# A change to a kernel

A Trainium2 kernel in raw Bass. Each change is traced through the code before it is run; then its result is given, and at the end why.

## The reference

~~~python
import numpy as np
import jax
import jax.numpy as jnp
def _softmax(x, axis=-1):
    return jax.nn.softmax(x, axis=axis)
def _gelu(x):
    return jax.nn.gelu(x, approximate=True)
def _silu(x):
    return jax.nn.silu(x)
def _sigmoid(x):
    return jax.nn.sigmoid(x)
def _layernorm(x, axis=-1, eps=1e-05):
    m = jnp.mean(x, axis=axis, keepdims=True)
    v = jnp.var(x, axis=axis, keepdims=True)
    return (x - m) / jnp.sqrt(v + eps)
def _scatter_add(tgt, idx, src, axis=0):
    return tgt.at[idx].add(src)
def _segment_sum(src, seg, n):
    return jax.ops.segment_sum(src, seg, n)
kernel_name = 'mk_adj_resnorm_d1_adj_r2_4501f5'
def setup_inputs(seed: int=0):
    np.random.seed(seed)
    _w = jnp.asarray
    def _rec_inputs():
        import jax
        import jax.numpy as jnp
        _gk = jax.random.key(seed)
        x = -9.806e-05 + 1 * jax.random.normal(jax.random.fold_in(_gk, 1), (8192, 128), jnp.float32)
        _w = (1.0 + jnp.arange(8192, dtype=jnp.float32)) ** (-0.5)
        _w = _w / _w.mean()
        _pij = jnp.clip(0.00195312 * _w[:, None] * _w[None, :], 0.0, 1.0)
        _a = jax.random.uniform(jax.random.fold_in(_gk, 2), (8192, 8192)) < _pij
        _af = _a.astype(jnp.float32)
        adj = _af
        return (x, adj)
    x, adj = _rec_inputs()
    def _L0_gnn_setup():
        import jax, jax.numpy as jnp
        import numpy as np
        N, IN, H, C = (2048, 128, 4, 32)
        HC = H * C
        EDGE_P = 0.008
        def _linear_params(key, fan_in, fan_out, bias=True):
            k1, k2 = jax.random.split(key)
            lim = 1.0 / np.sqrt(fan_in)
            W = jax.random.uniform(k1, (fan_in, fan_out), jnp.float32, -lim, lim)
            if not bias:
                return W
            b = jax.random.uniform(k2, (fan_out,), jnp.float32, -lim, lim)
            return (W, b)
        def _transformer_conv(x, adj, Wq, bq, Wk, bk, Wv, bv, Ws, bs, Wb):
            n = x.shape[0]
            q = (x @ Wq + bq).reshape(n, H, C)
            k = (x @ Wk + bk).reshape(n, H, C)
            v = (x @ Wv + bv).reshape(n, H, C)
            attn = jnp.einsum('nhc,mhc->hnm', q, k) / np.float32(np.sqrt(C))
            mask = adj == 0.0
            neg = jnp.where(mask[None], -jnp.inf, attn)
            m = jnp.max(neg, axis=-1, keepdims=True)
            all_inf = jnp.isneginf(m)
            e = jnp.where(mask[None], 0.0, jnp.exp(neg - jnp.where(all_inf, 0.0, m)))
            denom = jnp.sum(e, axis=-1, keepdims=True)
            alpha = e / jnp.where(denom == 0.0, 1.0, denom)
            out = jnp.einsum('hnm,mhc->hnc', alpha, v)
            out = jnp.transpose(out, (1, 2, 0)).reshape(n, C * H)
            x_r = x @ Ws + bs
            beta = jax.nn.sigmoid(jnp.concatenate([out, x_r, out - x_r], axis=-1) @ Wb)
            return beta * x_r + (1.0 - beta) * out
        key = jax.random.key(seed)
        ks = jax.random.split(key, 7)
        x = jax.random.normal(ks[0], (N, IN), jnp.float32)
        adj = (jax.random.uniform(ks[1], (N, N)) < EDGE_P).astype(jnp.float32)
        Wq, bq = _linear_params(ks[2], IN, HC)
        Wk, bk = _linear_params(ks[3], IN, HC)
        Wv, bv = _linear_params(ks[4], IN, HC)
        Ws, bs = _linear_params(ks[5], IN, HC)
        Wb = _linear_params(ks[6], 3 * HC, 1, bias=False)
        return dict(x=x, adj=adj, Wq=Wq, bq=bq, Wk=Wk, bk=bk, Wv=Wv, bv=bv, Ws=Ws, bs=bs, Wb=Wb)
    _L0_gnn_all = _L0_gnn_setup()
    _L0_gnn_in = {k: v for k, v in _L0_gnn_all.items() if k in ('Wq', 'bq', 'Wk', 'bk', 'Wv', 'bv', 'Ws', 'bs', 'Wb')}
    del _L0_gnn_all
    return {'x': x, 'adj': adj, 'L0_gnn_Wq': _L0_gnn_in['Wq'], 'L0_gnn_bq': _L0_gnn_in['bq'], 'L0_gnn_Wk': _L0_gnn_in['Wk'], 'L0_gnn_bk': _L0_gnn_in['bk'], 'L0_gnn_Wv': _L0_gnn_in['Wv'], 'L0_gnn_bv': _L0_gnn_in['bv'], 'L0_gnn_Ws': _L0_gnn_in['Ws'], 'L0_gnn_bs': _L0_gnn_in['bs'], 'L0_gnn_Wb': _L0_gnn_in['Wb']}
def reference(x, adj, L0_gnn_Wq, L0_gnn_bq, L0_gnn_Wk, L0_gnn_bk, L0_gnn_Wv, L0_gnn_bv, L0_gnn_Ws, L0_gnn_bs, L0_gnn_Wb):
    import jax
    import jax.numpy as jnp
    def _L0_gnn_ref(x, adj, Wq, bq, Wk, bk, Wv, bv, Ws, bs, Wb):
        import jax, jax.numpy as jnp
        import numpy as np
        N, IN, H, C = (2048, 128, 4, 32)
        HC = H * C
        EDGE_P = 0.008
        def _linear_params(key, fan_in, fan_out, bias=True):
            k1, k2 = jax.random.split(key)
            lim = 1.0 / np.sqrt(fan_in)
            W = jax.random.uniform(k1, (fan_in, fan_out), jnp.float32, -lim, lim)
            if not bias:
                return W
            b = jax.random.uniform(k2, (fan_out,), jnp.float32, -lim, lim)
            return (W, b)
        def _transformer_conv(x, adj, Wq, bq, Wk, bk, Wv, bv, Ws, bs, Wb):
            n = x.shape[0]
            q = (x @ Wq + bq).reshape(n, H, C)
            k = (x @ Wk + bk).reshape(n, H, C)
            v = (x @ Wv + bv).reshape(n, H, C)
            attn = jnp.einsum('nhc,mhc->hnm', q, k) / np.float32(np.sqrt(C))
            mask = adj == 0.0
            neg = jnp.where(mask[None], -jnp.inf, attn)
            m = jnp.max(neg, axis=-1, keepdims=True)
            all_inf = jnp.isneginf(m)
            e = jnp.where(mask[None], 0.0, jnp.exp(neg - jnp.where(all_inf, 0.0, m)))
            denom = jnp.sum(e, axis=-1, keepdims=True)
            alpha = e / jnp.where(denom == 0.0, 1.0, denom)
            out = jnp.einsum('hnm,mhc->hnc', alpha, v)
            out = jnp.transpose(out, (1, 2, 0)).reshape(n, C * H)
            x_r = x @ Ws + bs
            beta = jax.nn.sigmoid(jnp.concatenate([out, x_r, out - x_r], axis=-1) @ Wb)
            return beta * x_r + (1.0 - beta) * out
        return _transformer_conv(x, adj, Wq, bq, Wk, bk, Wv, bv, Ws, bs, Wb)
    x = _layernorm(x + _L0_gnn_ref(x, adj, L0_gnn_Wq, L0_gnn_bq, L0_gnn_Wk, L0_gnn_bk, L0_gnn_Wv, L0_gnn_bv, L0_gnn_Ws, L0_gnn_bs, L0_gnn_Wb), axis=-1)
    return x
_drawn_inputs = setup_inputs
def setup_inputs(seed=0):
    import zlib
    import numpy as np
    out = dict(_drawn_inputs(seed))
    spreads = {}
    factors = {'L0_gnn_bq': 21.456, 'L0_gnn_bk': 64.0}
    for name, (base, spread) in spreads.items():
        noise = np.random.default_rng([zlib.crc32(name.encode()), seed]).standard_normal(out[name].shape)
        drawn = base * np.exp(spread * noise) if base else spread * noise
        out[name] = jnp.asarray(drawn.astype(out[name].dtype))
    for name, factor in factors.items():
        out[name] = (out[name] * factor).astype(out[name].dtype)
    return out
~~~

## The kernel

This version passes the check below. Parts that the changes do not touch are left out, as marked.

~~~python
import concourse.bass as bass
from concourse import mybir
from contextlib import ExitStack
F32 = mybir.dt.float32
BF16 = mybir.dt.bfloat16
U32 = mybir.dt.uint32
I32 = mybir.dt.int32
ALU = mybir.AluOpType
ACT = mybir.ActivationFunctionType
AX = mybir.AxisListType.X
P = 128
N = 8192
D = 128
H, C = 4, 32
T = N // P
# ... lines 16 to 22 left out
PARTS = 4
PART = N // PARTS
ADJ_RING = PARTS + 1
SLABS = 16
WORD = N // SLABS
SLABS_A_PART = SLABS // PARTS
LEVELS = 3
CODE = 512
BASE = 127 * CODE
# ... lines 32 to 34 left out
WINDOWS = [[2, 3], [4, 5, 6, 7]] + [list(range(t, t + 8)) for t in range(8, T, 8)]
WINDOW = 8
SCAN_FROM = WINDOWS[1][0]
# ... lines 38 to 59 left out
    50: (11, 11, 10, 10, 10, 10, 10, 10), 51: (10, 10, 9, 9, 9, 9, 9, 9), 52: (9, 9, 9, 8, 8, 8, 8, 8),
    53: (8, 8, 8, 7, 7, 7, 7, 7), 54: (7, 7, 7, 6, 6, 6, 6, 6), 55: (6, 5, 5, 5, 5, 4, 4, 4),
    56: (19, 15, 14, 13, 13, 12, 12, 12), 57: (12, 11, 11, 11, 11, 11, 10, 10), 58: (10, 10, 10, 10, 10, 9, 9, 9),
    59: (9, 9, 9, 9, 9, 9, 8, 8), 60: (8, 8, 8, 8, 8, 8, 7, 7), 61: (7, 7, 7, 7, 7, 7, 7, 6),
    62: (6, 6, 6, 6, 6, 6, 6, 5), 63: (5, 5, 5, 4, 4, 4, 3, 3)}
SLOTS = [SLOTS_AT[t][0] for t in range(T)]
TOP = 80
LANES = 96
MAX_S = 24
KV_SLOTS = 60
FLIGHT = 6
O_RING = 3
RECS = 10
STAGES = 7
REC = 212
LIST_AT = D
NODE_AT = D + TOP
DEGREE_MAX = 1023
GATHER_US = 1.3
RUN = 12
SCAN_US = 15.0
# ... lines 81 to 87 left out
UNITS = [(p, c) for p in range(1, T) for c in range(n_chunks(p))]
UNIT_OF = {pc: k for k, pc in enumerate(UNITS)}
SIZES = [chunks(p)[c] for p, c in UNITS]
FOLD = 16
FOLDS = P // FOLD
FOLDED = {p: min(FOLDS, SLOTS_AT[p][0] - SLOTS_AT[p][1]) for p in (2, 4, 8, 16, 24, 40, 48)}
FOLD_AT = D + TOP + 1
FOLD_UNITS = {UNIT_OF[p, n_chunks(p) - 1]: i for i, p in enumerate(FOLDED)}
def folds(k):
    return FOLDED[UNITS[k][0]] if k in FOLD_UNITS else 0
def plain(k):
    return SIZES[k] - folds(k)
HELD = [plain(k) + (k in FOLD_UNITS) for k in range(len(UNITS))]
WINDOW_OF = {t: w for w, tiles in enumerate(WINDOWS) for t in tiles}
ORDER = [(k, s) for k in range(len(UNITS)) for s in range(HELD[k])]
ORDER_OF = {ks: i for i, ks in enumerate(ORDER)}
PAIR = 2
def lane_of(k, s):
    return ORDER_OF[k, s] // PAIR % 2
def lane_landed(k, s, lane):
    return 16 * sum(j % FLIGHT == k % FLIGHT and lane_of(j, i) == lane for j, i in ORDER[:ORDER_OF[k, s] + 1])
def half(k):
    return (HELD[k] + 1) // 2
def ring_plan():
    starts, free, pos = [], [], 0
    last = [0] * KV_SLOTS
    for k, s in enumerate(HELD):
        if pos + s > KV_SLOTS:
            pos = 0
        at_least = max(2 * (k + 1 - FLIGHT), 0)
        needs = [max([at_least] + last[pos:pos + i + 1]) for i in range(s)]
# ... lines 119 to 125 left out
def scan_plan():
    at, t, credit = {}, WINDOWS[1][0], 0.0
    for k, (p, c) in enumerate(UNITS):
        credit = min(credit + GATHER_US * (HELD[k] + (2 if c == 0 else 0)) / SCAN_US, 1.5)
# ... lines 130 to 136 left out
def batch_plan():
    batches = [[1]]
    for tiles in WINDOWS:
# ... lines 140 to 149 left out
def sort_plan():
    at = {}
    for b in BATCHES:
        if b[0] >= SCAN_FROM:
            for j, t in enumerate(b):
# ... lines 155 to 157 left out
KEYS_AT = {LISTED_AT[tiles[-1]]: w for w, tiles in enumerate(WINDOWS) if w > 0}
RANK_AT = {k + 1: w for k, w in KEYS_AT.items()}
PLACE_AT = {k + 2: w for k, w in KEYS_AT.items()}
def scatter_plan():
    at = {UNIT_OF[2, 0] - 1: 0}
    for k, w in KEYS_AT.items():
        last = UNIT_OF[WINDOWS[w][0], 0] - 1
        if w + 2 < len(WINDOWS):
            last = min(last, LISTED_AT[WINDOWS[w + 2][0]] - 1)
# ... lines 167 to 169 left out
def load_plan():
    at = {}
    scattered = {w: k for k, w in SCATTER_AT.items()}
    for p in range(WINDOWS[1][0], T):
# ... lines 174 to 178 left out
DCHUNKS = N // DKEYS
# ... lines 180 to 191 left out
PIECE_AT = piece_plan()
# ... lines 193 to 196 left out
def rows_with(p, s):
    return STEP * sum(n > s for n in SLOTS_AT[p]) if p in STEPPED else P
def steps_down(p):
    return [(STEP * (g + 1), SLOTS[p] - n) for g, n in enumerate(SLOTS_AT[p])][::-1]
def head_no(c, h):
    return H * c + h
def heads_begun(k):
    return sum(h is not None for u, (c, h) in PIECE_AT.items() if u < k)
def windows_ranked(k):
    return 1 + sum(u <= k for u in RANK_AT)
def multi_upto(p):
    return sum(n_chunks(v) > 1 for v in range(1, p + 1))
def first_slot(p, c):
    return sum(chunks(p)[:c])
def stores_of(b):
    return 16 * sum(g % STAGES == b for g in range(GROUPS))
def part_no(t, h):
    return PARTS * (t - 1) + h
def list_width(t):
    return max(LISTED[u] for u in WINDOWS[WINDOW_OF[t]]) if t > 1 else LISTED[1]
def rec_loads(p):
    return 16 * sum(1 + FOLDS * (u in FOLDED) for u in range(1, p + 1) if u % RECS == p % RECS)
def gnn_resnorm_kernel(nc, x, adj, Wq, bq, Wk, bk, Wv, bv, Ws, bs, Wb, x_cols, out):
    outer = ExitStack()
    with outer:
        kv_dram = nc.dram_tensor("kv_rows", (1 + N, 2 * D), F32, kind="Internal").ap()
        rec_dram = nc.dram_tensor("node_records", (N, REC), F32, kind="Internal").ap()
        late_dram = nc.dram_tensor("late_rows", (N, D), F32, kind="Internal").ap()
# ... lines 225 to 236 left out
        ones = keep("ones", [1, P], F32)
        sparse_tiles(nc, x, adj, Wq, bq, Wk, bk, Wv, bv, Ws, bs, Wb, kv_dram, x_cols, rec_dram, late_dram, ident, gate_w, eps_col, tile_list,
                     n_dense, n_late, w_all, b_row, bk_col, bq_col, ones, out)
def sparse_tiles(nc, x, adj, Wq, bq, Wk, bk, Wv, bv, Ws, bs, Wb, kv_dram, x_cols, rec_dram, late_dram, ident, gate_w, eps_col, tile_list,
                 n_dense, n_late, w_all, b_row, bk_col, bq_col, ones, out):
    ctx = ExitStack()
    with ctx:
        def sb(name, shape, dt):
            return ctx.enter_context(nc.sbuf_tensor("s_" + name, shape, dt))
        def bank(name, width=512):
            return ctx.enter_context(nc.psum_tensor("s_" + name, [P, width], F32))
        def sem(name):
            return ctx.enter_context(nc.semaphore("s_" + name))
# ... lines 250 to 284 left out
        adj_in = sb("adj_in", [P, ADJ_RING, PART], F32)
        mask = sb("mask", [P, 2, PART], BF16)
# ... lines 287 to 341 left out
        edges = sb("edges", [P, T, PARTS], F32)
# ... lines 343 to 364 left out
        empties = sb("empties", [P, T], F32)
# ... lines 366 to 389 left out
        places_ready = sem("places_ready")
        fold_ready = sem("fold_ready")
        fold_scored = sem("fold_scored")
        fold_gathered = sem("fold_gathered")
        fold_expd = sem("fold_expd")
        fold_spread = sem("fold_spread")
        bits_ready = sem("bits_ready")
# ... lines 397 to 403 stand in the diff
        part_packed = sem("part_packed")
        words_taken = sem("words_taken")
        words_checked = sem("words_checked")
        diag_ready = sem("diag_ready")
        keys_spread = sem("keys_spread")
        ranked = sem("ranked")
        spots_ready = sem("spots_ready")
        x_placed = [sem(f"x_placed{w}") for w in range(len(WINDOWS))]
        scattered = [sem(f"scattered{w}") for w in range(len(WINDOWS))]
        rec_loaded = [sem(f"rec_loaded{i}") for i in range(RECS)]
        gathered = [[sem(f"gathered{i}_{lane}") for lane in range(2)] for i in range(FLIGHT)]
        rows_turned = sem("rows_turned")
        xs_ready = sem("xs_ready")
        q_ready = sem("q_ready")
        r_copied = sem("r_copied")
        q_used = sem("q_used")
        shifted = sem("shifted")
        expd = sem("expd")
        weighted = sem("weighted")
        summed = sem("summed")
        below_ready = sem("below_ready")
# ... lines 425 to 473 left out
        l_turn = sem("l_turn")
        late_stored = sem("late_stored")
        x_stage = kv[:].rearrange("p s c -> p (s c)")
        xT = x_stage[:, 0:N]
        kv_stage = x_stage[:, 8192:8192 + STAGES * GROUP * 2 * D].rearrange("p (a j c) -> p a j c", a=STAGES, j=GROUP)
        rec_u = rec[:].bitcast(U32)
        rec_in_u = rec_in[:].bitcast(U32)
        steps = [(tiles, k, SLOTS[tiles[k]] - SLOTS[tiles[k + 1]]) for tiles in WINDOWS for k in range(len(tiles) - 1)]
        POOL_CONSTS = 27 + len(steps) + len(WINDOWS) + (T - 1) + (WINDOW - 1) + sum(len(steps_down(p)) for p in STEPPED)
        def need(eng, sem, value):
            if value > 0:
                eng.wait_ge(sem, value)
        def iterations(eng):
            eng.wait_ge(list_ready, 1)
            return eng.value_load(n_dense[0:1, 0:1], min_val=1, max_val=(T - 1) * (N // LKEYS) + 1)
        block = ctx.enter_context(nc.Block())
        @block.sync
        def _(sp):
            for k, w in enumerate((Wk, Wv)):
                sp.dma_start(w_all[:, k * D:(k + 1) * D], w).then_inc(kv_weights, 16)
            for k, b in enumerate((bk, bv)):
                sp.dma_start(b_row[0:1, k * D:(k + 1) * D], b.rearrange("(a c) -> a c", a=1)).then_inc(kv_weights, 16)
            for k in range(4):
                sp.dma_start(xT[:, k * N // 4:(k + 1) * N // 4], x_cols[:, k * N // 4:(k + 1) * N // 4]).then_inc(x_loaded[k], 16)
            for k, w in enumerate((Wq, Ws)):
                sp.dma_start(w_all[:, (2 + k) * D:(3 + k) * D], w).then_inc(weights_in, 16)
            for k, b in enumerate((bq, bs)):
# ... lines 501 to 505 left out
            sp.dma_start(d_x[:], x[0:P, :]).then_inc(d_rows_in, 16)
            def place_x(w):
                first, n = WINDOWS[w][0], len(WINDOWS[w])
                if w >= 2:
                    sp.wait_ge(scattered[w - 2], 16 * len(WINDOWS[w - 2]))
                sp.dma_start(rec[:, w % 2, 0:n, 0:D], x[first * P:(first + n) * P, :].rearrange("(j p) c -> p j c", p=P)
                             ).then_inc(x_placed[w], 16)
            def load_adj(q):
                t, h = 1 + q // PARTS, q % PARTS
                need(sp, masked, q - ADJ_RING + 1)
                sp.dma_start(adj_in[:, q % ADJ_RING], adj[t * P:(t + 1) * P, h * PART:(h + 1) * PART]
                             ).then_inc(adj_loaded[q % ADJ_RING], 16)
            def load_record(p):
                sp.wait_ge(scattered[WINDOW_OF[p]], 16 * len(WINDOWS[WINDOW_OF[p]]))
                need(sp, y_stored[p % RECS], 16 * ((p - 1) // RECS))
                if p not in FOLDED:
                    sp.dma_start(rec_in[:, p % RECS], rec_dram[p * P:(p + 1) * P, :]).then_inc(rec_loaded[p % RECS], 16)
                    return
                sp.dma_start(rec_in[:, p % RECS, 0:FOLD_AT], rec_dram[p * P:(p + 1) * P, 0:FOLD_AT]
                             ).then_inc(rec_loaded[p % RECS], 16)
                first = LIST_AT + SLOTS[p] - FOLDED[p]
# ... lines 527 to 533 left out
            def load_dense_rows(c):
                need(sp, d_summed, H * c)
                sp.dma_start(d_v[:], kv_dram[1 + c * DKEYS:1 + (c + 1) * DKEYS, D:2 * D].rearrange("(b p) c -> p b c", p=P)
                             ).then_inc(d_v_loaded, 16)
                sp.wait_ge(d_projected, c + 1)
                sp.dma_start(d_in[:], adj[0:P, c * DKEYS:(c + 1) * DKEYS]).then_inc(d_adj_loaded, 16)
            def fallback():
                n = iterations(sp)
                with sp.Fori(0, n) as i:
                    step = sp.snap(i + (N // LKEYS - 1))
                    place = sp.snap(step // (N // LKEYS))
                    col = sp.snap((step % (N // LKEYS)) * LKEYS)
                    tile = sp.value_load(tile_list[0:1, bass.ds(place, 1)], min_val=0, max_val=T - 1)
                    row = sp.snap(tile * P)
                    sp.dma_start(d_in[:, 0:LKEYS], adj[bass.ds(row, P), bass.ds(col, LKEYS)]).then_inc(l_loaded, 16)
# ... lines 549 to 551 left out
                    for b in range(LKEYS // P):
                        key = sp.snap(col + (1 + b * P))
                        sp.dma_start(d_v[:, b], kv_dram[bass.ds(key, P), D:2 * D]).then_inc(l_loaded, 16)
                    sp.wait_ge(l_y_ready, i + 1)
                    sp.dma_start(late_dram[bass.ds(row, P), :], d_kT[:, 0:D]).then_inc(l_stored, 16)
                    sp.wait_ge(l_stored, 16 * i + 16)
                    sp.sem_inc(l_turn, 1)
# ... lines 559 to 566 stand in the diff
                sp.wait_ge(kv_ready, 2 * (g + 1))
                sp.dma_start(kv_dram[row:row + GROUP * P, :].rearrange("(j p) c -> p j c", p=P),
                             kv_stage[:, g % STAGES]).then_inc(kv_stored[g % STAGES], 16)
            while q < PARTS * SCAN_FROM + ADJ_RING:
                load_adj(q)
                q += 1
            for p in WINDOWS[0]:
                load_record(p)
            place_x(2)
            for k in range(len(UNITS)):
                if k in SCATTER_AT and 2 < SCATTER_AT[k] + 2 < len(WINDOWS):
                    place_x(SCATTER_AT[k] + 2)
                if k - 1 in PIECE_AT and PIECE_AT[k - 1][1] is None:
# ... lines 580 to 582 left out
                if k + 2 in PIECE_AT and PIECE_AT[k + 2][1] is None:
# ... lines 584 to 588 left out
                if k in SCAN_AT:
                    while q < min(PARTS * (SCAN_AT[k] + 1) + ADJ_RING, PARTS * (T - 1)):
# ... lines 591 to 594 left out
            for r in range(RECS):
                sp.wait_ge(y_stored[r], 16 * sum(p % RECS == r for p in range(1, T)))
# ... lines 597 to 603 left out
        def _(pool):
            nc.gpsimd.memset(ident[:], 0.0).then_inc(consts, 1)
            nc.gpsimd.memset(ones[:], 1.0).then_inc(consts, 1)
# ... lines 607 to 621 left out
            nc.gpsimd.iota(node_key[:], pattern=[[-P, T]], base=N - 1, channel_multiplier=-1,
# ... lines 623 to 636 left out
            nc.gpsimd.memset(l_step[:], float(N // LKEYS - 1)).then_inc(consts, 1)
# ... lines 638 to 642 left out
            for tiles in WINDOWS:
# ... lines 644 to 647 left out
            for tiles, k, step in steps:
                nc.gpsimd.memset(slot_step[:, tiles[0]:tiles[-1] + 1, k:k + 1], float(step)).then_inc(consts, 1)
            for g in range(P // STEP):
                pool.wait_ge(consts, POOL_CONSTS - (P // STEP - g) * len(STEPPED))
                for p in STEPPED:
                    rows, n = steps_down(p)[g]
                    nc.gpsimd.memset(least_empty[0:rows, p:p + 1], float(n)).then_inc(consts, 1)
            pool.wait_ge(consts, POOL_CONSTS)
            last_node = pool.to_reg(N - 1)
            last_row = pool.to_reg(N)
            run = {"transfers": 0, "gathers": 0}
            def pause_before(n):
                if run["transfers"] + n > RUN and run["gathers"] > PAIR:
                    k, s = ORDER[(run["gathers"] - 1) // PAIR * PAIR - 1]
                    pool.wait_ge(gathered[k % FLIGHT][lane_of(k, s)], lane_landed(k, s, lane_of(k, s)))
                    run["transfers"] = 0
                run["transfers"] += n
            def scatter_records(w):
                pause_before(len(WINDOWS[w]))
                pool.wait_ge(x_placed[w], 16)
                pool.wait_ge(spots_ready, w + 1)
                for j, t in enumerate(WINDOWS[w]):
                    nc.gpsimd.indirect_dma_start(
                        out=rec_dram[:, :], out_offset=bass.IndirectOffsetOnAxis(ap=spot[:, t:t + 1], axis=0),
                        in_=rec[:, w % 2, j], in_offset=None,
                        bounds_check=last_node, oob_is_err=False).then_inc(scattered[w], 16)
            def store_rows(p):
                r = p % RECS
                pause_before(1)
                pool.wait_ge(y_ready, p)
                nc.gpsimd.indirect_dma_start(
                    out=out[:, :], out_offset=bass.IndirectOffsetOnAxis(ap=rec_in_u[:, r, NODE_AT:NODE_AT + 1], axis=0),
                    in_=y_out[:, r], in_offset=None,
# ... lines 681 to 687 stand in the diff
                    scatter_records(SCATTER_AT[k])
                if c == 0 and p > 1:
                    pool.wait_ge(rec_loaded[p % RECS], rec_loads(p))
                for s in range(HELD[k]):
                    if s == 0 or FREE[k][s] > FREE[k][s - 1]:
                        need(pool, summed, FREE[k][s])
                    if p == 1 and (first_slot(1, c) + s) % 8 == 0:
                        pool.wait_ge(first_listed, (first_slot(1, c) + s) // 8 + 1)
                    col, n = LIST_AT + first_slot(p, c) + s, rows_with(p, first_slot(p, c) + s)
                    if s == plain(k):
                        col, n = FOLD_AT, P
                    pause_before(1)
                    run["gathers"] += 1
                    nc.gpsimd.indirect_dma_start(
                        out=kv[0:n, START[k] + s], out_offset=None, in_=kv_dram[:, :],
                        in_offset=bass.IndirectOffsetOnAxis(ap=rec_in_u[0:n, p % RECS, col:col + 1], axis=0),
                        bounds_check=last_row, oob_is_err=False).then_inc(gathered[k % FLIGHT][lane_of(k, s)], 16)
                if c == n_chunks(p) - 1 and p > BEHIND:
                    store_rows(p - BEHIND)
            for p in range(T - BEHIND, T):
                store_rows(p)
        @block.tensor
        def _(pe):
            def project_kv(g):
                pe.wait_ge(x_loaded[g // 4], 16)
                for half in range(2):
# ... lines 714 to 718 left out
                                                w_all[:, 0:2 * D], start=True, stop=True)
                    last.then_inc(kv_summed, 1)
            def pack_part(t, h):
                w, k = ps_w[t % 2], part_no(t, h)
                if h == 0:
                    need(pe, words_checked, t - 2)
                    nc.tensor.matmul(w[:], place_w[:], place[:], start=True, stop=False)
                pe.wait_ge(masked, k + 1)
                for s in range(SLABS_A_PART):
                    slab = h * SLABS_A_PART + s
                    last = nc.tensor.matmul(w[:], bit_w[:, slab], mask[:, k % 2, s * WORD:(s + 1) * WORD],
                                            start=False, stop=(slab == SLABS - 1))
                last.then_inc(part_packed, 1)
            def pack_words(t):
                for h in range(PARTS):
                    pack_part(t, h)
            def spread_keys(w):
                n = len(WINDOWS[w])
                pe.wait_ge(diag_ready, w + 1)
# ... lines 738 to 748 left out
            def project_qr(p):
                pe.wait_ge(xs_ready, p)
                need(pe, q_used, p - 2)
                if p in FOLDED:
                    nc.tensor.matmul(fold_q[p % 2], ones[:], b_row[0:1, 2 * D:3 * D], start=True, stop=False)
                    nc.tensor.matmul(fold_q[p % 2], fold_xs[:], w_all[:, 2 * D:3 * D], start=False, stop=True)
                nc.tensor.matmul(ps_q[p % 2][:, 0:2 * D], ones[:], b_row[0:1, 2 * D:4 * D], start=True, stop=False)
# ... lines 756 to 767 left out
            def begin_piece(k):
# ... lines 769 to 771 left out
                if h is None:
# ... lines 773 to 800 left out
            def fallback():
                n = iterations(pe)
                with pe.Fori(0, n) as i:
# ... lines 804 to 807 left out
                    nc.tensor.matmul(ps_key[:, 512:512 + D], ones[:], b_row[0:1, 3 * D:4 * D], start=True, stop=False)
# ... lines 809 to 834 left out
            nc.tensor.matmul(ps_key[:, 0:2 * D], ones[:], b_row[0:1, 0:2 * D], start=True, stop=True).then_inc(bias_spread, 1)
# ... lines 836 to 844 left out
            nc.tensor.matmul(ps_x[:, 0:2 * D], ones[:], gw_row, start=True, stop=True).then_inc(gate_spread, 1)
# ... lines 846 to 851 left out
            nc.tensor.matmul(ps_key[:, P:2 * P], ones[:], b_row[0:1, 3 * D:4 * D], start=True, stop=False)
# ... lines 853 to 859 left out
            for k, (p, c) in enumerate(UNITS):
# ... lines 861 to 881 left out
                piece = k in PIECE_AT and PIECE_AT[k][1] is not None
# ... lines 883 to 895 left out
                if k == OVER_AT:
                    pe.wait_ge(over_ready, 1)
                    pe.wait_ge(ranked, len(WINDOWS))
# ... lines 899 to 903 left out
        def _(act):
            act.preload_act_table_set("natural_log_exp_and_others")
            def mask_part(t, h):
                q = part_no(t, h)
                act.wait_ge(adj_loaded[q % ADJ_RING], 16 * (q // ADJ_RING + 1))
                need(act, part_packed, q - 1)
                nc.scalar.activation(mask[:, q % 2], adj_in[:, q % ADJ_RING], ACT.Sign,
                                     accum_out=edges[:, t, h:h + 1]).then_inc(masked, 1)
            def check_words(t):
                act.wait_ge(words_taken, t)
                nc.scalar.activation(ps_w[t % 2][:], ps_w[t % 2][:], ACT.Sign, bias=floor_col[:],
                                     accum_out=not_below[:, t:t + 1]).then_inc(words_checked, 1)
            def mask_tile(t):
                for h in range(PARTS):
                    mask_part(t, h)
            def rank_window(w):
                n = len(WINDOWS[w])
                act.wait_ge(keys_spread, w + 1)
                for t in WINDOWS[w]:
                    act.drain()
                    last = nc.scalar.activation(signs[:, 0:n * P], ps_key[:, 0:n * P], ACT.Sign, bias=neg_key[:, t:t + 1],
                                                accum_out=ahead[:, t:t + 1])
# ... lines 926 to 936 left out
            def exp_chunk(k):
                p, w = UNITS[k][0], SIZES[k] * H
# ... lines 939 to 966 left out
            def exp_piece(k):
                c, h = PIECE_AT[k]
                act.wait_ge(d_shifted, head_no(c, h) + 1)
                nc.scalar.activation(d_e[:], ps_key[:], ACT.Exp, bias=d_shift[:, c, h:h + 1], scale=SCALE,
                                     accum_out=d_den[:, c, h:h + 1]).then_inc(d_expd, 1)
# ... lines 972 to 985 left out
            def fallback():
                n = iterations(act)
                with act.Fori(0, n) as i:
# ... lines 989 to 994 left out
                    for h in range(H):
                        last = nc.scalar.activation(d_e[:, h * LKEYS:(h + 1) * LKEYS], ps_key[:, h * LKEYS:(h + 1) * LKEYS],
                                                    ACT.Exp, bias=l_shift[:, h:h + 1], scale=SCALE,
                                                    accum_out=l_sum[:, h:h + 1])
                    last.then_inc(l_expd, 1)
                    act.wait_ge(l_turned, i + 1)
                    nc.scalar.copy(d_wT[:], ps_key[:]).then_inc(l_wT_ready, 1)
                    act.wait_ge(l_z_ready, i + 1)
                    nc.scalar.activation(d_ez[:], d_z[:], ACT.Exp, scale=-1.0).then_inc(l_ez_ready, 1)
                    act.wait_ge(l_var_ready, i + 1)
                    nc.scalar.activation(d_lnv[:], d_mv[:, 1:2], ACT.Ln, bias=eps_col[:])
                    act.drain()
                    nc.scalar.activation(d_rstd[:], d_lnv[:], ACT.Exp, scale=-0.5).then_inc(l_rstd_ready, 1)
            act.wait_ge(x_loaded[0], 16)
            for q in range(PARTS):
                act.dma_start(adj_in[:, q], adj[P:2 * P, q * PART:(q + 1) * PART]).then_inc(adj_loaded[q], 16)
            act.wait_ge(consts, 6)
            for s in range(SLABS):
                last = nc.scalar.mul(bit_w[:, s], ident[:], float(CODE << s))
            last.then_inc(bits_ready, 1)
            mask_tile(1)
            act.wait_ge(consts, 19)
            copy_xs(1)
            copy_r(1)
            act.wait_ge(d_q_summed, 1)
# ... lines 1020 to 1029 left out
            for k, (p, c) in enumerate(UNITS):
# ... lines 1031 to 1038 left out
                begun, ended = PIECE_AT.get(k), PIECE_AT.get(k - 1)
                if ended and ended[1] is not None:
                    copy_sums(k - 1)
                exp_chunk(k)
                if k and UNITS[k - 1][1] == 0 and UNITS[k - 1][0] > 1:
                    normalize(UNITS[k - 1][0] - 1)
# ... lines 1045 to 1047 left out
                if begun and begun[1] is None:
# ... lines 1049 to 1053 left out
                if begun and begun[1] is not None:
# ... lines 1055 to 1057 left out
                if begun and begun[1] is not None:
# ... lines 1059 to 1073 left out
            if UNITS[-1][1] == 0:
# ... lines 1075 to 1078 left out
        def _(dve):
            def score_fold(k):
                p, n = UNITS[k][0], folds(k)
# ... lines 1082 to 1084 left out
                nc.vector.tensor_reduce(fold_s[:], part.rearrange("p (h c) -> p h c", h=H), AX, ALU.add)
# ... lines 1086 to 1090 left out
            def weigh_fold(k):
# ... lines 1092 to 1097 left out
                nc.vector.tensor_reduce(fold_s[:], fold_x[:, 0:n * H].rearrange("p (g h) -> p h g", h=H), AX, ALU.add)
                dve.drain()
                v = kv[:, START[k] + plain(k), D:2 * D].rearrange("p (h c) -> p h c", h=H)
                return nc.vector.tensor_tensor(v, v, fold_s[:].unsqueeze(2).to_broadcast([P, H, C]), ALU.mult)
            def score_chunk(k):
                p, c = UNITS[k]
                r, b, s = p % 2, START[k], SIZES[k]
# ... lines 1105 to 1111 stand in the diff
                if k in FOLD_UNITS:
                    score_fold(k)
                m = plain(k)
                part = kv[:, b:b + m, 0:D]
                nc.vector.tensor_tensor(part, part, ps_q[r][:, 0:D].unsqueeze(1).to_broadcast([P, m, D]), ALU.mult)
                dve.drain()
                nc.vector.tensor_reduce(raw[:, 0:m * H].rearrange("p (s h) -> p s h", h=H), part.rearrange("p s (h c) -> p s h c", h=H), AX, ALU.add)
                if k in FOLD_UNITS:
                    dve.wait_ge(fold_gathered, FOLD_UNITS[k] + 1)
                    nc.vector.tensor_copy(raw[0:FOLD, m * H:s * H], fold_rows[:, 0:folds(k) * H])
# ... lines 1122 to 1124 left out
                nc.vector.scalar_tensor_tensor(
                    out=sc_sh, in0=empty[:, o:o + s].unsqueeze(2).to_broadcast([P, s, H]), scalar=MASKED,
                    in1=raw[:, 0:s * H].rearrange("p (s h) -> p s h", h=H), op0=ALU.mult, op1=ALU.add)
# ... lines 1128 to 1133 left out
            def weigh_chunk(k):
                p, c = UNITS[k]
# ... lines 1136 to 1144 left out
                last = nc.vector.tensor_reduce(dens[:, r, c], e[r][:, 0:s * H].rearrange("p (s h) -> p h s", h=H), AX,
                                               ALU.add)
                if c == n_chunks(p) - 1:
                    last.then_inc(q_used, 1)
            def take_words(t, begin=0, end=2 * N):
# ... lines 1150 to 1152 left out
                for step in range(begin, min(end, 2 * list_rounds(t) - 1)):
                    k = (step + 1) // 2
                    if step == 0:
                        dve.wait_ge(part_packed, part_no(t, PARTS - 1) + 1)
# ... lines 1157 to 1164 left out
            def decode_words(batch):
# ... lines 1166 to 1172 left out
                nc.vector.tensor_scalar(wlev[:, 0, 0:every], whigh[:, 0:every], 32768.0, None, ALU.add)
# ... lines 1174 to 1186 left out
                nc.vector.scalar_tensor_tensor(
                    out=cand[:, :, 0:every], in0=wexp[:, :, 0:every], scalar=float(CODE),
                    in1=wpos[:, 0:every].unsqueeze(1).to_broadcast([P, LEVELS, every]), op0=ALU.mult, op1=ALU.add)
# ... lines 1190 to 1195 left out
            def write_rows(slots, codes, first, end):
                return nc.vector.tensor_scalar(slots[..., LIST_AT + first:LIST_AT + end], codes[..., first:end],
                                               float(BASE - 1), float(BASE - 1), ALU.max, ALU.subtract)
# ... lines 1199 to 1208 left out
                        nc.vector.match_replace(all_cand, got[:, 8 * k:8 * k + 8], all_cand, 0.0)
                        dve.drain()
            def write_lists(batch):
                t, m, n = batch[0], len(batch), 8 * list_rounds(batch[0])
                w = WINDOW_OF[t]
                j, width = t - WINDOWS[w][0], list_width(t)
                slots = rec_u[:, w % 2, j:j + m]
# ... lines 1216 to 1222 stand in the diff
                nc.vector.tensor_scalar(spare[:, 0:m * n], top[:, 0:m * n], float(BASE), None, ALU.is_lt)
                dve.drain()
                nc.vector.tensor_reduce(unused[:, batch[0]:batch[-1] + 1],
                                        spare[:, 0:m * n].rearrange("p (t n) -> p t n", t=m), AX, ALU.add)
            def list_edges(t):
                decode_words([t])
                if t == 1:
# ... lines 1230 to 1236 left out
            def make_keys(w):
                tiles, n = slice(WINDOWS[w][0], WINDOWS[w][-1] + 1), len(WINDOWS[w])
                dve.drain()
                nc.vector.tensor_reduce(degree[:, tiles], edges[:, tiles], AX, ALU.add)
                dve.drain()
                nc.vector.tensor_scalar(key[:, tiles], degree[:, tiles], float(DEGREE_MAX), float(N), ALU.min, ALU.mult)
                dve.drain()
                nc.vector.tensor_tensor(key[:, tiles], key[:, tiles], node_key[:, tiles], ALU.add)
# ... lines 1245 to 1249 left out
            def find_spots(w):
                first, n = WINDOWS[w][0], len(WINDOWS[w])
# ... lines 1252 to 1254 left out
                nc.vector.tensor_scalar(rank[:, tiles], ahead[:, tiles], 0.5, 0.5 * (n * P - 1), ALU.mult, ALU.add)
                nc.vector.tensor_scalar(spot[:, tiles], ahead[:, tiles], 0.5, 0.5 * (n * P - 1) + first * P, ALU.mult,
                                        ALU.add).then_inc(spots_ready, 1)
# ... lines 1258 to 1264 left out
            def attend(p):
# ... lines 1266 to 1269 left out
                if n > 1:
# ... lines 1271 to 1278 left out
                    nc.vector.tensor_reduce(osum[:], parts[:, 0:n].rearrange("p n c -> p c n"), AX, ALU.add)
                    nc.vector.tensor_reduce(den[:], dtmp[:, 0:n].rearrange("p n h -> p h n"), AX, ALU.add)
# ... lines 1281 to 1290 left out
                nc.vector.tensor_tensor_reduce(out=junk, in0=o_r[:, o], in1=gate_w[:], scale=1.0, scalar=0.0,
                                               op0=ALU.mult, op1=ALU.add, accum_out=z[:, r:r + 1]).then_inc(z_ready, 1)
                nc.vector.tensor_tensor(diff[:], o_r[:, o, D:2 * D], o_r[:, o, 0:D], ALU.subtract)
                nc.vector.tensor_tensor(base[:], rec_in[:, p % RECS, 0:D], o_r[:, o, 0:D], ALU.add)
            def gate(p):
# ... lines 1296 to 1300 left out
                nc.vector.scalar_tensor_tensor(out=y[:, r], in0=diff[:], scalar=beta[:], in1=base[:], op0=ALU.mult,
                                               op1=ALU.add)
# ... lines 1303 to 1324 left out
            def finish_rows(sums, total, own, mine, z, z_sem, ez, ez_sem, mv, var_sem, rstd, rstd_sem, turn, res, res_sem):
# ... lines 1326 to 1334 left out
                nc.vector.tensor_tensor_reduce(out=junk, in0=mine, in1=gate_w[:], scale=1.0, scalar=0.0,
                                               op0=ALU.mult, op1=ALU.add, accum_out=z).then_inc(z_sem, 1)
                nc.vector.tensor_tensor(diff[:], mine[:, D:2 * D], mine[:, 0:D], ALU.subtract)
                nc.vector.tensor_tensor(base[:], own, mine[:, 0:D], ALU.add)
                dve.wait_ge(ez_sem, turn)
                nc.vector.tensor_scalar(ez, ez, 1.0, None, ALU.add)
# ... lines 1341 to 1343 left out
                nc.vector.scalar_tensor_tensor(out=row_y, in0=diff[:], scalar=beta[:], in1=base[:], op0=ALU.mult,
                                               op1=ALU.add)
# ... lines 1346 to 1351 left out
            def finish_first():
# ... lines 1353 to 1362 left out
                nc.vector.tensor_reduce(osum[:], d_part[:].rearrange("p n c -> p c n"), AX, ALU.add)
                nc.vector.tensor_reduce(den[:], d_den[:].rearrange("p n h -> p h n"), AX, ALU.add)
# ... lines 1365 to 1367 left out
            def flag_tiles():
                nc.vector.tensor_tensor(earlier, rank_edge[:].unsqueeze(1).to_broadcast([P, T, WINDOW - 1]),
                                        rank[:].unsqueeze(2).to_broadcast([P, T, WINDOW - 1]), ALU.is_gt)
                nc.vector.tensor_reduce(degree[:, 1:2], edges[:, 1:2], AX, ALU.add)
# ... lines 1372 to 1375 left out
                nc.vector.tensor_scalar(unused[:], unused[:], 0.5, None, ALU.is_lt)
                nc.vector.tensor_scalar(left_over[:], left_over[:], 0.0, None, ALU.is_gt)
                nc.vector.tensor_scalar(not_below[:], not_below[:], WORD - 1.5, None, ALU.is_lt)
                dve.drain()
                nc.vector.tensor_reduce(slots_of[:], earlier, AX, ALU.add)
# ... lines 1381 to 1383 left out
                nc.vector.tensor_tensor(slots_of[:], slots_of[:], slot_last[:], ALU.add)
                nc.vector.tensor_tensor(over[:], over[:], left_over[:], ALU.max)
                dve.drain()
                nc.vector.tensor_tensor(slots_of[:], degree[:], slots_of[:], ALU.is_gt)
# ... lines 1388 to 1392 left out
                nc.vector.tensor_tensor(key[:, few], empties[:, few], least_empty[:, few], ALU.is_lt)
                dve.drain()
                for w, tiles in enumerate(WINDOWS):
# ... lines 1396 to 1400 left out
            def list_tiles():
                dve.wait_ge(over_summed, 1)
                nc.vector.tensor_scalar(left[:], ps_key[0:1, 0:T], 0.0, None, ALU.is_gt)
                dve.drain()
                nc.vector.tensor_reduce(nleft[:], left[:], AX, ALU.add)
# ... lines 1406 to 1408 left out
                nc.vector.tensor_scalar(n_dense[:], nleft[:], float(N // LKEYS), float(1 - N // LKEYS), ALU.mult, ALU.add)
# ... lines 1410 to 1414 left out
                nc.vector.tensor_scalar(tile_list[:], ranked_tiles[:], -1.0, float(T), ALU.mult, ALU.add).then_inc(list_ready, 1)
            def fallback():
                n = iterations(dve)
                with dve.Fori(0, n) as i:
# ... lines 1419 to 1421 left out
                    nc.vector.tensor_scalar(l_limit[:], l_step[:], 0.5, 2e30, ALU.is_gt, ALU.mult)
                    dve.drain()
                    nc.vector.tensor_scalar(l_limit[:], l_limit[:], -1e30, None, ALU.add)
                    nc.vector.tensor_scalar(l_step[:], l_step[:], 1.0, None, ALU.add)
                    dve.drain()
                    nc.vector.tensor_scalar(l_max[:, 0:1], l_step[:], N // LKEYS - 0.5, float(-(N // LKEYS)), ALU.is_gt,
# ... lines 1428 to 1430 left out
                    nc.vector.tensor_tensor(l_step[:], l_step[:], l_max[:, 0:1], ALU.add)
# ... lines 1432 to 1448 left out
                    nc.vector.tensor_tensor(l_den[:], l_den[:], l_sum[:], ALU.add)
                    dve.wait_ge(l_summed, i + 1)
                    nc.vector.tensor_tensor(l_o[:], l_o[:], ps_key[:, 0:D], ALU.add)
# ... lines 1452 to 1463 left out
            nc.vector.tensor_reduce(fold_mask[:], ident[:].rearrange("p (g r) -> p g r", g=FOLDS), AX, ALU.add)
            nc.vector.tensor_reduce(fold_w[:], ident[:].rearrange("p (g r) -> p r g", g=FOLDS), AX,
                                    ALU.add).then_inc(fold_ready, 1)
            def add_kv_bias(g):
                need(dve, kv_stored[g % STAGES], 16 * (g // STAGES))
                for half in range(2):
# ... lines 1470 to 1474 left out
                    nc.vector.tensor_tensor(kv_stage[:, g % STAGES, 2 * half:2 * half + 2],
                                            ps_kv[b % 4].rearrange("p (j c) -> p j c", j=2),
                                            b_kv.unsqueeze(1).to_broadcast([P, 2, 2 * D]), ALU.add).then_inc(kv_ready, 1)
# ... lines 1478 to 1480 left out
            for g in range(GROUPS):
                add_kv_bias(g)
                if g == 8:
                    dve.wait_ge(weights_in, 16 * 7)
                    nc.vector.tensor_tensor(gw_row[0:1, 0:D], wb_row[0:1, 0:D], wb_row[0:1, 2 * D:3 * D], ALU.add)
# ... lines 1486 to 1501 left out
            for k, (p, c) in enumerate(UNITS):
                begun, ended = PIECE_AT.get(k), PIECE_AT.get(k - 1)
                score_chunk(k)
                if ended and ended[1] is None:
# ... lines 1506 to 1510 left out
                if begun and begun[1] is not None:
# ... lines 1512 to 1544 left out
_INS = ['x', 'adj', 'L0_gnn_Wq', 'L0_gnn_bq', 'L0_gnn_Wk', 'L0_gnn_bk', 'L0_gnn_Wv', 'L0_gnn_bv', 'L0_gnn_Ws',
# ... lines 1546 to 1564 left out
~~~

## The check

Each version is built for the chip and then run in the instruction-level simulator with its race detector on. The run must end, and the outputs must be finite and agree with the reference within bounds. A version can fail by a data race, a semaphore race, a deadlock, NaN or inf, wrong values, a read of memory that it has not written, or a refusal by the build. The simulator fills memory that was never written with NaN and refuses most reads of bytes that still belong to an earlier tile. The race detector takes semaphore waits and drains, with what follows from them, as order. Queue order serves between TensorE's matmuls and transposes, except in the row-tile case below; on another engine it does not order a compute instruction's write after an earlier compute instruction's read, whatever the distance. It also counts as data races, when nothing orders them, two engines on one PSUM bank and 32-partition quadrant, reads included; two matmuls from different row tiles of one tiling mode into one bank and quadrant; and two Pool instructions in which different Q7 cores both read or both write the same 16 partitions, the cores being counted from each operand's start partition. A wait on an engine's compute instruction covers its earlier compute instructions. Most reads of SBUF or PSUM bytes last written under another tensor's name are refused, padding included.

## Change 1, to the kernel above

~~~diff
--- before.py
+++ after.py
@@ -397,7 +397,6 @@
         first_listed = sem("first_listed")
         kv_summed = sem("kv_summed")
         kv_ready = sem("kv_ready")
-        pad_stored = sem("pad_stored")
         kv_stored = [sem(f"kv_stored{i}") for i in range(STAGES)]
         adj_loaded = [sem(f"adj_loaded{i}") for i in range(ADJ_RING)]
         masked = sem("masked")
@@ -559,8 +558,6 @@
             for w in range(2):
                 place_x(w)
             sp.wait_ge(consts, 2)
-            for k in range(2):
-                sp.dma_start(kv_dram[0:1, k * D:(k + 1) * D], ones[:]).then_inc(pad_stored, 16)
             q = PARTS
             for g in range(GROUPS):
                 row = 1 + g * GROUP * P
@@ -681,7 +678,6 @@
                     bounds_check=last_node, oob_is_err=False).then_inc(y_stored[r], 16)
             for b in range(STAGES):
                 pool.wait_ge(kv_stored[b], stores_of(b))
-            pool.wait_ge(pad_stored, 16 * 2)
             pool.wait_ge(d_q_summed, 1)
             for k, (p, c) in enumerate(UNITS):
                 if k in SCATTER_AT:
@@ -1105,7 +1101,7 @@
                 if c == 0:
                     dve.wait_ge(rec_loaded[p % RECS], rec_loads(p))
                     nc.vector.tensor_scalar(empty[:, 0:SLOTS[p]], rec_in_u[:, p % RECS, LIST_AT:LIST_AT + SLOTS[p]],
-                                            0.5, 0.0, ALU.is_lt, ALU.add, accum_out=empties[:, p:p + 1])
+                                            N + 0.5, 0.0, ALU.is_gt, ALU.add, accum_out=empties[:, p:p + 1])
                     dve.wait_ge(r_copied, p)
                 for lane in range(2):
                     dve.wait_ge(gathered[k % FLIGHT][lane], lane_landed(k, HELD[k] - 1, lane))
@@ -1216,7 +1212,7 @@
                 if w >= 2 and t == WINDOWS[w][0]:
                     dve.wait_ge(scattered[w - 2], 16 * len(WINDOWS[w - 2]))
                 if n < width:
-                    nc.vector.memset(slots[:, :, LIST_AT + n:LIST_AT + width], 0.0)
+                    nc.vector.memset(slots[:, :, LIST_AT + n:LIST_AT + width], BASE - 1)
                 write_rows(slots, top[:, 0:m * n].rearrange("p (t n) -> p t n", t=m), 0, min(n, width))
             def count_unused(batch):
                 m, n = len(batch), 8 * list_rounds(batch[0])
~~~

### Trace

1. Hunks in diff order.
   - (a) The `pad_stored` semaphore is removed.
   - (b) On sync, the two DMAs of `ones[:]` into `kv_dram[0:1, 0:128]` and `kv_dram[0:1, 128:256]` are removed. `sp.wait_ge(consts, 2)` stays.
   - (c) On Pool, `pool.wait_ge(pad_stored, 16 * 2)` is removed.
   - (d) In `score_chunk`, `empty` and its accumulator `empties[:, p]` become "index > N + 0.5" instead of "index < 0.5".
   - (e) In `write_lists`, the tail memset of `slots[:, :, LIST_AT+n : LIST_AT+width]` becomes `BASE - 1` = 127*512 - 1 = 65023.

2. Semaphore bookkeeping for (a) to (c). The printed increments of `pad_stored` were the two DMAs, 16 each, and the printed wait was for 32. Both sides go, so no wait is left short. Pool still waits for `kv_stored[b]` at `stores_of(b)` for all seven stages before the first gather, so rows 1..8192 have landed. The Trainium skill's DMA page makes the full count the sign that data landed. Deadlock from the removed block: none in the printed lines.

3. Who writes row 0 of `kv_dram` now? The group stores use `row = 1 + g * GROUP * P`. With g = 0 they begin at row 1, a middle g begins later still, and the last group ends at row 8192. The tensor has 1 + N = 8193 rows and is `kind="Internal"`. Row 0 was written only by the removed pair; no other printed line stores to it. It now stays unwritten for the whole run. The question is whether anything still reads it.

4. What index does an empty slot carry? `write_rows` is unchanged: `float(BASE - 1), float(BASE - 1), ALU.max, ALU.subtract`. A real edge has code `wexp*CODE + wpos`, at least BASE, since `count_unused` treats `top < BASE` as unused.
   - First key: code 65024, max 65024, minus 65023 gives row 1.
   - Last key: code 65024 + 8191 = 73215 gives 8192, row N.
   - An unused candidate, or one replaced by 0.0 in `match_replace`: max(0, 65023) - 65023 = 0.

   So every empty place in the first `min(n, width)` columns still holds index 0. The sentinel did not move there.

5. The tail memset of (e) covers only columns n to width, when n < width. There 65023 is stored in the uint32 view, exactly representable. In the gather, `bounds_check=last_row, oob_is_err=False` with last_row = 8192 drops it, and `kv` keeps earlier bytes. Are these bytes unwritten? `xT` covers elements 0 to 8191 of the `kv` view and `kv_stage` the staging area after it, both views of `kv` itself. With 60 slots of 256 elements (15360), the staging reaches the end if GROUP is 4; that constant is left out. The mask of (d), 65023 > 8192.5, would mark these slots. This part is consistent with the new test.

6. Are index-0 places really gathered? Lists come in rounds of eight and all nodes of a tile share the slot count. For tile 56 the row in `SLOTS_AT` runs 19, 15, 14, 13, 13, 12, 12, 12, so nodes of lower degree in one group have unused places. `rows_with` trims only in groups of STEP rows, by bounds that hold for the whole group. Random degrees leave some node below its group's bound; the kernel's own `empty` mask and `least_empty` count exist for that. Such a node gives index 0, in bounds, so the DMA fetches row 0 into `kv[0:n, START[k] + s]`.

7. Is that fetched row masked? The new test gives 0 > 8192.5 = 0, so `empty` is 0 and no MASKED term is added. Even a masked slot would not help: `part * ps_q` runs on the row first and the sum follows, and a NaN plus a finite term is NaN. Row 0 is never written, so the simulator supplies NaN there. It enters `kv`, then `raw`, the maximum or exponent, `dens` and the rows stored by `store_rows`. Tile 1's own list lines are left out, but tiles 2 to 63 with `write_lists` suffice.

8. Could the fallback hide this? `empties[:, p]` now misses those places, so `empties < least_empty` may flag stepped tiles for recomputation. That comes after the gathers and after VectorE has handled the NaN, and it cannot remove NaN met on the way.

9. The operands in (d) and (e) are immediates on VectorE over SBUF with the same shapes and ports as before, so no new legality question or access order arises.

10. Weighing: the certain fault is the index 0 still produced by `write_rows`, which fetches an unstored row 0 and is not masked. It is at root a read of unwritten DRAM, met as NaN because such memory is NaN-filled, so NaN is ranked first and a refused unwritten read second. Zero-filled memory would give wrong values instead. The forecast is failure by NaN.

Verdict before the run: it produces NaN or inf (chance of passing: 4 in 100).

### Result

The version produced NaN or inf.

~~~text
NonfiniteError: kv_rows has 256 nan elements, 0.78125% of the runs that the gather moves
~~~

## Trying a fix

Steps 3, 4 and 6 found it: `write_rows` still yields 0 for an unused place, and row 0 of `kv_rows` is unstored. The 256 NaN elements are one row of `2 * D`; 0.78125% makes it one of 128 rows. `write_rows` must supply an index above N.

~~~diff
--- before.py
+++ after.py
@@ -1191,6 +1191,9 @@
                                         spare[:, 0:every].rearrange("p (t n) -> p t n", t=m), AX, ALU.max)
             def write_rows(slots, codes, first, end):
-                return nc.vector.tensor_scalar(slots[..., LIST_AT + first:LIST_AT + end], codes[..., first:end],
-                                               float(BASE - 1), float(BASE - 1), ALU.max, ALU.subtract)
+                rows, found = slots[..., LIST_AT + first:LIST_AT + end], codes[..., first:end]
+                nc.vector.tensor_scalar(rows, found, float(BASE), float(2 * BASE), ALU.is_lt, ALU.mult)
+                dve.drain()
+                return nc.vector.scalar_tensor_tensor(out=rows, in0=found, scalar=float(BASE - 1), in1=rows,
+                                                      op0=ALU.subtract, op1=ALU.add)
             def sort_rows(t):
                 rounds, j = list_rounds(t), BATCH_OF[t].index(t)
~~~

Codes from BASE upward still give 1 to 8192. A code from 0 to 65023 gives 65025 to 130048, which `last_row` drops and the new `empty` test marks. The drain orders the two writes, and the returned instruction is still the last. Remaining risks are the mixed dtypes of the second instruction and stale `kv` bytes multiplied again in later turns of the ring; rows cut by `rows_with` already take that path, so a pass is likelier. Chance of passing: 77 in 100.

The patched version produced NaN or inf.

~~~text
NonfiniteError: kv_rows has 3072 nan elements, 17.391304347826086% of the runs that the gather moves
~~~

### A second try, on top of the first

The first fault is gone and another shows. 3072 NaN elements are 12 rows of 256; 17.391304347826086% makes them 12 of 69 rows moved, so most unused places are now dropped but some still hold 0. `write_lists` writes only up to `width`, while a record carries TOP columns. A fold gather always uses P rows, even where `FOLDED[p]` is below FOLDS, so it likely loads columns past `width`. Window 2 has eight tiles and reuses the half of `rec` in which window 0 filled two; six of eight are then never listed beyond `width`. Their zeros likely come from a left-out initial fill. Change 1 set this off by dropping row 0. The repair must fill every column up to TOP, in the tail memset, after the constants.

~~~diff
--- before.py
+++ after.py
@@ -1215,6 +1215,7 @@
                 if w >= 2 and t == WINDOWS[w][0]:
                     dve.wait_ge(scattered[w - 2], 16 * len(WINDOWS[w - 2]))
-                if n < width:
-                    nc.vector.memset(slots[:, :, LIST_AT + n:LIST_AT + width], BASE - 1)
+                if min(n, width) < TOP:
+                    dve.wait_ge(consts, POOL_CONSTS)
+                    nc.vector.memset(slots[:, :, LIST_AT + min(n, width):LIST_AT + TOP], BASE - 1)
                 write_rows(slots, top[:, 0:m * n].rearrange("p (t n) -> p t n", t=m), 0, min(n, width))
             def count_unused(batch):
~~~

Every list column of `rec` up to `NODE_AT` now holds a row of `kv_rows` or 65023, which `last_row` drops. The wait for `scattered[w - 2]` covers the longer write, and Pool itself waits for `POOL_CONSTS`, so the new wait should end. Left open are a second source of zeros in left-out lines and stale fold rows of `kv` whose products might grow; a pass is likelier. Chance of passing: 68 in 100.

The patched version passed the check.

The pass confirms both patches together: unused places in `write_rows` and the columns after the listed ones up to TOP now hold indices above N, and nothing of the change is given up. It does not prove the guess at zeros from a left-out fill, nor that the fold gather used them, since the lines that load its column are left out, nor that the wait for `POOL_CONSTS` is needed; a chip run was not made. The message gives 12 of 69 rows. "a row of `kv_rows` or 65023" is false: `write_rows` also leaves 65025 to 130048.

## Why change 1 failed

The code sets the rule: every index that a line can leave in an unused list place must be one that the mask marks, and must either be dropped by the bounds check or name a written, finite row. Before the change, index 0 fetched a row of finite ones, and `is_lt` 0.5 marked the slot, so an unused list place left at 0 did no harm.

The second run adds a rule: with the padding row gone, every column that a gather can use as an index needs a valid row or an index above `last_row`, including columns past `width`, which `write_lists` did not fill. The fold gather has `n = P`, so its surplus groups likely take such columns. Those zeros passed the check while row 0 was written. Whether they would harm a result on a chip is open: `raw` takes only `folds(k)` groups of the fold, and other lines that use the fold are left out. The NaN fill is the checker's.

A chip would be harmed by the first fault too, by the code: 0 > N + 0.5 is false, so an arbitrary row 0 is scored as a real edge. The fallback might recompute tiles it flags, but nothing printed shows that for all tiles (not run).

The trace in hindsight. The trace's forecast was right. Steps 3, 4 and 6 decided it. Step 7 supplies the failed mask; its path through `raw` and `dens` was not run, since the messages stop at `kv_rows`.

Step 6 is too broad in "all nodes of a tile share the slot count": `SLOTS` is one count for a tile's list, but for a tile in `STEPPED` `rows_with` goes by `SLOTS_AT`, by group of STEP rows, as its later sentences use. Step 6 is false on `least_empty`: `steps_down` sets it to the slots trimmed from a group, so `empties < least_empty` marks a node with more neighbours than its group's bound, not one below it. The recounts of 65023, 73215 and 15360 hold.

Step 5 rightly stops the memset at `width`, but the trace never asks what a fold column may fetch beyond it. The second run, with 69 rows moved, bears out that indices above `last_row` are dropped, and the patched version passed with the skipped slots keeping earlier `kv` bytes. Whether the fallback would hide the fault, step 8, stays open. Step 5 left GROUP open; step 7 set tile 1's unseen list lines aside.

To carry over. When a change moves the sentinel of empty slots and drops the padding row it pointed to, recompute the index from every line that produces one, here `write_rows` as well as the memset, and check each against the bounds check and the mask; then look for columns that those lines do not fill but a gather may still use.
